# A change to a kernel

A Trainium2 kernel in raw Bass. Each change is traced through the code before it is run; then its result is given, and at the end why.

## The inputs

From the reference program:

~~~python
kernel_name = 'mk_decoder_postln_d4_seqx_r8_a9c818'
~~~

The reference program's inputs, by name, type and shape:

~~~text
x: float32 [16, 64, 128]
ctx_1024: float32 [16, 64, 128]
mask_BxSx1_ff1: float32 [16, 64, 1]
mask_BxS2_bk0: bool [16, 64]
mask_SxS2_bk1: bool [64, 64]
mask_Bx1xSxS2_ik1: int32 [16, 1, 64, 64]
L0_attn_Wq_w: float32 [128, 128]
L0_attn_Wq_b: float32 [128]
L0_attn_Wk_w: float32 [128, 128]
L0_attn_Wk_b: float32 [128]
L0_attn_Wv_w: float32 [128, 128]
L0_attn_Wv_b: float32 [128]
L0_attn_Wo_w: float32 [128, 128]
L0_attn_Wo_b: float32 [128]
L0_attn_Ww_w: float32 [16, 128]
L0_attn_Ww_b: float32 [16]
L0_attn_Wr_w: float32 [16, 128]
L0_attn_Wr_b: float32 [16]
L0_xattn_WQ: float32 [128, 128]
L0_xattn_bQ: float32 [128]
L0_xattn_WK: float32 [128, 128]
L0_xattn_bK: float32 [128]
L0_xattn_WV: float32 [128, 128]
L0_xattn_bV: float32 [128]
L0_xattn_WO: float32 [128, 128]
L0_xattn_bO: float32 [128]
L0_ffn_wqkv: float32 [2, 128, 1536]
L0_ffn_q_scale: float32 [2, 64]
L0_ffn_k_scale: float32 [2, 64]
L0_ffn_wo: float32 [2, 512, 128]
L0_ffn_ln_g: float32 [2, 128]
L0_ffn_ln_b: float32 [2, 128]
L0_ffn_w1: float32 [2, 128, 682]
L0_ffn_b1: float32 [2, 682]
L0_ffn_w2: float32 [2, 341, 128]
L0_ffn_b2: float32 [2, 128]
L1_attn_W_qkv: float32 [384, 128]
L1_xattn_Wq: float32 [128, 128]
L1_xattn_bq: float32 [128]
L1_xattn_Wk: float32 [128, 128]
L1_xattn_bk: float32 [128]
L1_xattn_Wv: float32 [128, 128]
L1_xattn_bv: float32 [128]
L1_xattn_Wo: float32 [128, 128]
L1_xattn_bo: float32 [128]
L1_ffn_scores: float32 [512, 8]
L1_ffn_expert_weights: float32 [512, 2]
L1_ffn_top_experts: int32 [512, 2]
L1_ffn_w1: float32 [128, 1024]
L1_ffn_w2: float32 [1024, 128]
L2_attn_W_in: float32 [128, 128]
L2_attn_b_in: float32 [128]
L2_attn_W_out: float32 [128, 128]
L2_attn_b_out: float32 [128]
L2_attn_decay: float32 []
L2_attn_mix: float32 []
L2_xattn_Wqkv: float32 [128, 384]
L2_xattn_bqkv: float32 [384]
L2_xattn_Wo: float32 [128, 128]
L2_xattn_bo: float32 [128]
L2_ffn_w_router: float32 [16, 128]
L2_ffn_gate_up_proj: float32 [16, 128, 512]
L2_ffn_down_proj: float32 [16, 256, 128]
L2_ffn_w_gate: float32 [256, 128]
L2_ffn_w_up: float32 [256, 128]
L2_ffn_w_down: float32 [128, 256]
L3_attn_W_q: float32 [128, 128]
L3_attn_W_k: float32 [128, 128]
L3_attn_W_v: float32 [128, 128]
L3_attn_W_o: float32 [128, 128]
L3_attn_b_o: float32 [128]
L3_attn_rel_emb: float32 [511, 8]
L3_xattn_Wq: float32 [128, 128]
L3_xattn_Wk: float32 [128, 128]
L3_xattn_Wv: float32 [128, 128]
L3_xattn_Wo: float32 [128, 128]
L3_ffn_Wg: float32 [8, 128]
L3_ffn_W1: float32 [8, 128, 512]
L3_ffn_b1: float32 [8, 512]
L3_ffn_W2: float32 [8, 512, 128]
L3_ffn_b2: float32 [8, 128]
~~~

## The kernel

This version passes the check below. Parts that the changes do not touch are left out, as marked.

~~~python
from contextlib import ExitStack
import numpy as np
import concourse.bass as bass
from concourse import mybir
ALU = mybir.AluOpType
ACT = mybir.ActivationFunctionType
F32 = mybir.dt.float32
I32 = mybir.dt.int32
U8 = mybir.dt.uint8
BF16 = mybir.dt.bfloat16
AX = mybir.AxisListType
P = 128
B, S = 16, 64
TOK = B * S
HALF = TOK // 2
NB = HALF // S
NT = HALF // P
HID = int(P * 4 * 2 / 3)
CH = [(0, 128), (128, 128), (256, HID - 256)]
EPS = 1e-5
BIG = 3e38
NE2, NF2 = 16, 256
NE3, NF3 = 8, 512
ATT = ["x0", "a1", "x1", "x2", "a3", "x3"]
FIRST = [("Aw", 416), ("Ab", 416), ("ident", 128), ("blocks", 128), ("seq_of", 8), ("neghalf", 1)]
REST = [("Ao", 128), ("Abo", 128), ("fold", 64), ("par16", 2), ("par32", 2), ("pair16", 8), ("quad16", 4), ("quad32", 8),
        ("causal", 64), ("not_first", 512), ("down16", 16), ("down8", 8), ("cosq", 64), ("sinq", 64),
        ("cosk", 64), ("sink", 64)]
for _a in ATT:
    REST += [(f"{_a}.q", 128), (f"{_a}.k", 128), (f"{_a}.v", 128), (f"{_a}.o", 128),
             (f"{_a}.bq", 1), (f"{_a}.bk", 1), (f"{_a}.bv", 128), (f"{_a}.bo", 128)]
for _l in range(2):
    REST += [(f"f{_l}.b1a", 3), (f"f{_l}.b1g", 3), (f"f{_l}.b2", 1), (f"f{_l}.g", 1), (f"f{_l}.b", 1),
             (f"f{_l}.qs", 64), (f"f{_l}.ks", 64), (f"f{_l}.qsr", 64), (f"f{_l}.ksr", 64)]
REST += [("ema.in", 128), ("ema.out", 128), ("ema.bin", 1), ("ema.bout", 128),
         ("decay", 1), ("mix", 1), ("e2.r", 16), ("e2.g", 256), ("e2.u", 256), ("e2.d", 256),
         ("e3.r", 8), ("e3.b1", 32), ("e3.b2", 128), ("rel", 64)]
EARLY = []
for _l in range(2):
    EARLY += [(f"f{_l}.wqkv", 1536), (f"f{_l}.wo", 512), (f"f{_l}.w1", 2 * HID), (f"f{_l}.w2", 384)]
EARLY += [("g.w1", 1024), ("g.w2", 1024)]
def columns(names):
    at, n = {}, 0
    for name, w in names:
        at[name] = (n, w)
        n += w
    return at, n
class Tally:
    def __init__(self):
        self.count = {}
    def __call__(self, sem, n=1):
        self.count[id(sem)] = self.count.get(id(sem), 0) + n
        return self.count[id(sem)]
    def now(self, sem):
        return self.count.get(id(sem), 0)
ATT_STEPS = {"project": 0, "kv": -0.01, "scores": 1.91, "turn": 2.92, "values": 3.93, "fold": 5.24,
             "residual": 6.22, "finish": 7.26}
REL_STEPS = {"project": 0, "kv": -0.01, "rel": 1.01, "scores": 4.64, "turn": 5.65, "values": 6.66, "fold": 7.97,
             "residual": 8.95, "finish": 9.99}
TAIL_STEPS = {"back": 0, "residual": 1.0, "finish": 2.72}
EMA_STEPS = {"mix": 0, "inner": 1.01, "back": 2.02, "residual": 3.03, "finish": 4.04}
CONTEXT_EARLY = (3.0, 1.0)
GAP = 1.37
SHIFT = {("dve", "finish"): -0.5, ("dve", "project"): 0.24, ("act", "turn"): -0.03, ("pool", "project"): -0.3,
# ... lines 65 to 82 left out
def lagged(steps, n):
    for i in range(n + len(steps)):
        for lag, step in enumerate(steps):
            if 0 <= i - lag < n:
                yield step, i - lag
LOCAL_STEPS = {"rotate": -0.01, "turn_qk": 0.7, "scores": 2.01, "soft": 3.02, "turn": 4.03, "values": 5.04,
               "out": 6.05, "shift": 6.79, "stats": 8.07, "norm": 9.38, "up": 10.39, "down": 11.4}
BETWEEN_STEPS = {"again": 12.41, "feed": 13.12}
LOCAL_SHIFT = {("dve", "stats"): -0.6, ("dve", "up"): 0.3, ("act", "values"): -0.3, ("pool", "stats"): -0.3}
def local_order(layer, engine):
    steps = LOCAL_STEPS | (BETWEEN_STEPS if layer == 0 else {})
    return [(step, t) for _, step, t in sorted(
        (t + after + LOCAL_SHIFT.get((engine, step), 0), step, t) for step, after in steps.items() for t in range(NT))]
MIX0 = ["project", "scale", "state", "mix"]
def decoder(nc, small, early, xperm, xtok, ctxT, mrow, mcol, mtok, pad_rows, att_rows, ik_rows, exw,
# ... lines 98 to 101 left out
    scratch = nc.dram_tensor("rel_scratch", (NB, P * 512), F32, kind="Internal")
    with ExitStack() as ctx:
        def sb(name, shape, dt=F32):
            return ctx.enter_context(nc.sbuf_tensor(name, shape, dt))
        def sem(name):
            return ctx.enter_context(nc.semaphore(name))
        W = sb("W", [P, width])
        big = sb("big", [P, ewidth + NT * 1024])
        pairs = sb("pairs", [P, 8, HALF])
        X = sb("X", [P, NT, P])
        X1 = sb("X1", [P, NT, P])
        XB = sb("XB", [P, NT, P])
        XT = sb("XT", [P, HALF])
        HT = sb("HT", [P, NB, S])
        CT = sb("CT", [P, HALF])
        Q = sb("Q", [P, NB, 2, S])
        VX = sb("VX", [P, NT, 8, 34])
        VX32 = sb("VX32", [P, NT, 16, 18])
        sm = sb("sm", [P, 4, 512])
        mx = sb("mx", [P, 4, 8])
        pr = sb("pr", [P, 2, 8, 2, S])
        pT = sb("pT", [P, 2, 8, P])
        rs = sb("rs", [P, 2, 8, 2])
        ON = sb("ON", [P, NT, 2, P])
        oT = sb("oT", [P, 2, P])
        cap = sb("cap", [P, 3, NB, S])
        bkm = sb("bkm", [P, 6, 16])
        relp = sb("relp", [P, 8, S])
        rot = sb("rot", [P, 2, 4, S])
        m_row = sb("m_row", [P, NB, S])
        m_col = sb("m_col", [P, NB])
        m_tok = sb("m_tok", [P, NT])
        m_pad = sb("m_pad", [P, NB, S], U8)
        m_att = sb("m_att", [P, S], U8)
        m_ik = sb("m_ik", [P, NB, S], I32)
        ew2 = sb("ew2", [P, NT, 2])
        ew = sb("ew", [P, NT])
        omix = sb("omix", [P, 1])
        res = sb("res", [P, 2, P])
        st = sb("st", [P, 2, 6])
        mv = sb("mv", [P, 2, 2])
        veps = sb("veps", [P, 2, 1])
        rstd = sb("rstd", [P, 2, 1])
        YF = sb("YF", [P, HALF])
        G = sb("G", [P, 4, HALF])
# ... lines 147 to 158 left out
        QM = sb("QM", [P, 4, 2, 2, S])
        PM = sb("PM", [P, 4, 2, P])
        HS = sb("HS", [P, 2, 2, S])
        ss = sb("ss", [P, NT, 16])
        rn = sb("rn", [P, NT, 16])
        def w(name, a=0, b=None):
            o, n = at[name]
            return W[:, o + a:o + (n if b is None else b)]
        def early_w(name, a=0, b=None):
            o, n = eat[name]
            return big[:, o + a:o + (n if b is None else b)]
        M1, M2 = pairs[:, 0:4, :], pairs[:, 4:8, :]
        RAW = big[:, ewidth:ewidth + NT * 1024].rearrange("p (t i n) -> p t i n", t=NT, i=2)
        KT = [pT[:, 1, 0:4, :], pT[:, 1, 4:8, :]]
# ... lines 173 to 175 left out
        VS = G
        RB = [QM[:, 0:2].rearrange("p a b c q -> p (a b c q)"), QM[:, 2:4].rearrange("p a b c q -> p (a b c q)"),
# ... lines 178 to 180 left out
        def room(a, n, pattern, **k):
            return big[:, a:a + n].rearrange(pattern, **k)
        XP = big[:, 7424:7424 + TOK]
        Z = room(512, 832, "p (j n) -> p j n", j=2)
        SQ = room(1536, 512, "p (j n) -> p j n", j=2)
        RN = room(2048, 64, "p (j n) -> p j n", j=2)
        SS = room(2112, 64, "p (j n) -> p j n", j=2)
        SG = room(2176, 64, "p (j n) -> p j n", j=2)
        QK = room(2304, 512, "p (j n) -> p j n", j=2)
        VW = room(2816, 256, "p (j n) -> p j n", j=2)
        VJ = room(3072, 2048, "p (j s n) -> p j s n", j=2, s=8)
        AM = room(5120, 2048, "p (j s n) -> p j s n", j=2, s=8)
        QTp = room(7168, 256, "p (j n) -> p j n", j=2)
        gu_w = room(0, 8192, "p (e n) -> p e n", e=NE2)
        dn_w = room(8192, 4096, "p (e c n) -> p e c n", e=NE2, c=2)
        w1_w = room(0, 4096, "p (e n) -> p e n", e=NE3)
        w2_w = room(4096, 4096, "p (e c n) -> p e c n", e=NE3, c=4)
        bank = [ctx.enter_context(nc.psum_tensor(f"bank{i}", [P, 512], F32)) for i in range(8)]
        S0, S1, T0, T1, F0, F1, OB, YB = bank
        first_in = sem("first_in")
        rest_in = sem("rest_in")
        pool_init = sem("pool_init")
        init_pool = sem("init_pool")
        init_dve = sem("init_dve")
        init_act = sem("init_act")
        turn_done = sem("turn_done")
        go_pe, go_act, go_dve, go_pool = (sem(f"go_{e}") for e in ("pe", "act", "dve", "pool"))
        turn_sems = [turn_done]
        def tsem(name):
            q = sem(name)
            turn_sems.append(q)
            return q
        xp_in, x_in, ctx_in, masks_in, ew_in = (tsem(n) for n in ("xp_in", "x_in", "ctx_in", "masks_in", "ew_in"))
        f0_in, f1_in, g_in, e2_in, e3_in = (tsem(n) for n in ("f0_in", "f1_in", "g_in", "e2_in", "e3_in"))
        rel_stored = [tsem(f"rel_stored{i}") for i in range(2)]
        rel_back = [tsem(f"rel_back{i}") for i in range(4)]
        out_sent = tsem("out_sent")
        dma_sems = turn_sems[1:]
        dve_link, act_link, pool_link = tsem("dve_link"), tsem("act_link"), tsem("pool_link")
        (proj_full, qT_full, state_full, mix_full, qv_full, k_full, scored, turned, valued, folded, y_full,
         x_turned, qk_full, rot_full, shifted, restored, normed, up_full, down_full, rel_full, logit_full,
         choice_full, picked, gate_full, o3_full, v2_full, valued2, b2_full) = (tsem(n) for n in (
             "proj_full", "qT_full", "state_full", "mix_full", "qv_full", "k_full", "scored", "turned",
             "valued", "folded", "y_full", "x_turned", "qk_full", "rot_full", "shifted", "restored", "normed",
             "up_full", "down_full", "rel_full", "logit_full", "choice_full", "picked", "gate_full", "o3_full", "v2_full", "valued2",
             "b2_full"))
        (sig_ready, qT_ready, ot_stored, k_split, exped, pt_ready, o_ready, xt_ready, squared, raw_ready, v2_ready, qm_ready,
         kt_ready, pm_ready, ot_ready, hs_ready, h2_ready, act_ready, yf_ready, rel_ready, choice_ready,
         gt_ready) = (tsem(n) for n in (
             "sig_ready", "qT_ready", "ot_stored", "k_split", "exped", "pt_ready", "o_ready", "xt_ready", "squared", "raw_ready",
             "v2_ready", "qm_ready", "kt_ready", "pm_ready", "ot_ready", "hs_ready", "h2_ready", "act_ready",
             "yf_ready", "rel_ready", "choice_ready", "gt_ready"))
        (z_ready, ss_ready, qk_ready, vw_ready, am_ready, qv_split, capped, mx_ready, centered, on_ready,
         var_ready, x_ready, summed, m2_ready, rotated, zr_ready, sum_ready, x1_ready, back_used, hn_ready, h_ready, rel_added, y_used,
         inp_ready, ema_ready, lg_ready, one_ready, xs_ready, xe_ready, o3_used, gap_ready, acc_ready) = (
# ... lines 236 to 252 left out
        BIASED = ("a0", "x0", "x1", "ema", "x2", "a3")
        LAST_NORM = 12 * NT
        def tile(ap, t):
            return ap[:, t * P:(t + 1) * P]
        def PR(t):
            return pr[:, t % 2, 0:4, :, :].rearrange("p h b k -> p (h b k)")
        def keys(u):
            return pairs[:, 0:4, (u % 4) * P:(u % 4 + 1) * P]
        def bc(ap, shape, dim):
            return ap.unsqueeze(dim).to_broadcast(shape)
# ... lines 263 to 265 left out
            def clear(sems):
                for q in sems:
                    sp.sem_clear(q)
            def go():
                for q in (go_pe, go_act, go_dve, go_pool):
                    sp.sem_inc(q, 1)
# ... lines 272 to 325 left out
        def _(pe):
            due = Tally()
            hold = {}
            def fill(b, used_by):
                if b in hold:
                    pe.wait_ge(*hold[b])
                hold[b] = (used_by, due(used_by))
                return bank[b]
            def end_of_turn():
                pe.drain().then_inc(turn_done, 1)
                hold.clear()
                due.count.clear()
            def start_of_turn():
                pe.wait_ge(go_pe, 1)
                pe.sem_clear(go_pe)
# ... lines 341 to 344 left out
            for step, g in lagged(MIX0, 8):
                j = g % 2
                if step == "project":
                    ps = fill(j, z_ready)
                    mm(ps[:, 0:416], tile(XP, g), w("Aw"), start=True, stop=True).then_inc(proj_full, 1)
                if step == "state":
                    pe.wait_ge(qk_ready, due(qk_ready))
                    pe.transpose(fill(2, qT_ready)[:, 0:P], QK[:, j, 0:P], ident).then_inc(qT_full, 1)
                    pe.wait_ge(vj_ready, due(vj_ready))
                    for h in range(2):
# ... lines 355 to 365 left out
            end_of_turn()
            def x_to_features(src, t, b=6):
                pe.transpose(fill(b, xt_ready)[:, 0:P], src[:, t, :], ident).then_inc(x_turned, 1)
            def chain(*stages):
                at_ = {}
                for name, step, u, t, s_ in chain_order(stages, "pe"):
                    a = att.get(name)
                    if a:
                        wide = a["heads"] == 16
                        V, blk = (VX, 34) if wide else (VX32, 18)
                        src = CT if a["ctx"] else XT
                    if step == "inner":
                        pe.wait_ge(inp_ready, due(inp_ready))
                        mm(fill(4, act_ready)[:, 0:P], w("ema.in"), tile(YF, t), start=True, stop=True).then_inc(up_full, 1)
                    if step == "back":
                        ps = fill(7, y_used)
                        if name == "a0":
                            mm(ps[:, 0:P], tile(OTh, t), w("Ao"), start=True, stop=True).then_inc(y_full, 1)
                        elif name == "ema":
                            pe.wait_ge(ema_ready, due(ema_ready))
                            mm(ps[:, 0:P], tile(G[:, 1, :], t), w("ema.out"), start=True, stop=True).then_inc(y_full, 1)
                        else:
                            pe.transpose(ps[:, 0:P], tile(YF, t), ident).then_inc(y_full, 1)
                    if step == "kv":
                        if a["ctx"]:
                            pe.wait_ge(ctx_in, 16)
                        else:
                            pe.wait_ge(xt_ready, at_["x", t])
                        mm(fill(5, k_split)[:, 0:P], w(f"{name}.k"), tile(src, t), start=True, stop=True).then_inc(k_full, 1)
                        at_["k", u] = due.now(k_split)
                        if s_ == 0:
                            mm(fill(4, qv_split)[:, 0:P], tile(src, t), w(f"{name}.v"), start=True,
                               stop=True).then_inc(qv_full, 1)
                    if step == "project" and s_ == 0:
                        pe.wait_ge(xt_ready, at_["x", t])
                        mm(fill(4, qv_split)[:, 0:P], w(f"{name}.q"), tile(XT, t), start=True,
                           stop=True).then_inc(qv_full, 1)
                        at_["q", t] = due.now(qv_split)
                    if step == "rel":
                        pe.wait_ge(qv_split, at_["q", t])
                        for b in range(2):
                            mm(fill(6 + b, rel_ready)[:, :], Q[:, 2 * t + b, :, :].rearrange("p c q -> p (c q)"),
                               relp[:, :, :].rearrange("p h k -> p (h k)"), start=True, stop=True).then_inc(rel_full, 1)
                    if step == "scores":
                        pe.wait_ge(qv_split, at_["q", t])
                        pe.wait_ge(k_split, at_["k", u])
                        freed = {None: centered, "rel": rel_added}.get(a["mask"], capped)
                        ps = [fill(r, freed) for r in range(2)]
# ... lines 414 to 421 left out
                    if step == "turn":
                        pe.wait_ge(exped, due(exped, 2))
                        for h in range(2):
                            ps = fill(2 + h, pt_ready)
                            for p in range(4):
                                last = pe.transpose(tile(ps, p), pr[:, u % 2, 4 * h + p, :, :].rearrange(
                                    "p b k -> p (b k)"), ident)
                            last.then_inc(turned, 1)
                        at_["p", u] = due.now(pt_ready)
                    if step == "values":
                        pe.wait_ge(pt_ready, at_["p", u])
                        ps = fill(6, on_ready)
                        for p in range(8):
                            last = mm(ps[:, p * blk:(p + 1) * blk], pT[:, u % 2, p, :], V[:, t, 8 * s_ + p, :],
                                      start=True, stop=True)
                        last.then_inc(valued, 1)
                        at_["on", t] = due.now(on_ready)
                    if step == "fold":
                        pe.wait_ge(on_ready, at_["on", t])
                        ps = fill(4, o_ready)
                        for b in range(2):
                            last = mm(ps[:, b * S:(b + 1) * S], ON[:, t, b, :], w("fold"), start=True, stop=True)
                        last.then_inc(folded, 1)
                        at_["o", t] = due.now(o_ready)
                    if step == "residual" and a:
                        pe.wait_ge(o_ready, at_["o", t])
# ... lines 448 to 452 left out
            def first_ffn(l):
# ... lines 454 to 464 left out
                for step, t in local_order(l, "pe"):
# ... lines 466 to 509 left out
                    if step == "shift":
                        pe.wait_ge(x1_ready, o["x", t])
                        pe.transpose(fill(3, hs_ready)[:, 0:P], X1[:, t, :], ident).then_inc(shifted, 1)
                        o["s", t] = due.now(hs_ready)
                    if step == "stats":
                        pe.wait_ge(hs_ready, o["s", t])
                        pe.transpose(fill(3, back_used)[:, 0:P], HS[:, t % 2, :, :].rearrange("p b k -> p (b k)"),
                                     ident).then_inc(restored, 1)
                    if step == "norm":
                        pe.wait_ge(hn_ready, due(hn_ready))
                        pe.transpose(fill(3, h2_ready)[:, 0:P], res[:, t % 2, :], ident).then_inc(normed, 1)
                        o["h2", t] = due.now(h2_ready)
                    if step == "up":
# ... lines 523 to 538 left out
                    if step == "again":
                        pe.wait_ge(yf_ready, o["yf", t])
                        pe.transpose(fill(7, x1_ready)[:, 0:P], tile(YF, t), ident).then_inc(y_full, 1)
                        o["x", t] = due.now(x1_ready)
                    if step == "feed":
# ... lines 544 to 561 left out
            def logits(name, n):
                pe.wait_ge(xt_ready, due.now(xt_ready))
                ps = fill(6, lg_ready)
                for t in range(NT):
                    last = mm(ps[:, t * n:(t + 1) * n], tile(XT, t), w(name), start=True, stop=True)
                last.then_inc(logit_full, 1)
# ... lines 568 to 570 left out
                def up(k):
                    if k == 0:
                        rhs = XT[:, :]
                    else:
                        pe.wait_ge(xe_ready, k)
                        rhs = G[:, k % 2, :]
                    for c in range(2):
                        for i, b in enumerate((4 + c, 2 + c)):
                            ps = fill(b, act_ready if i == 0 else h_ready)
                            lhs = (w("e2.g" if i == 0 else "e2.u", c * P, (c + 1) * P) if k == 0 else
                                   gu_w[:, k - 1, i * NF2 + c * P:i * NF2 + (c + 1) * P])
                            mm(ps[:, :], lhs, rhs, start=True, stop=True).then_inc(up_full, 1)
                    h_at[k] = due.now(h_ready)
                def choose(k):
                    mm(fill(0, xe_ready)[:, :], pick[:, k - 1, :], oneT[:, :], start=True,
                       stop=True).then_inc(picked, 1)
                def down_(k):
                    pe.wait_ge(h_ready, h_at[k])
                    for c in range(2):
                        first, stop = (k == 0 and c == 0), (k == NE2 and c == 1)
                        ps = fill(6, yf_ready) if first else OB
                        lhs = w("e2.d", c * P, (c + 1) * P) if k == 0 else dn_w[:, k - 1, c, :]
                        last = mm(ps[:, :], lhs, sm[:, 2 * (k % 2) + c, :], start=first, stop=stop)
                    if k == NE2:
                        last.then_inc(down_full, 1)
# ... lines 596 to 616 left out
            def top2_ffn():
                logits("e3.r", NE3)
                act_at = {}
                def up(e):
                    for c in range(4):
                        mm(fill(4 + c % 2, act_ready)[:, :], w1_w[:, e, c * P:(c + 1) * P], XT[:, :],
                           start=True, stop=True).then_inc(up_full, 1)
                    act_at[e] = due.now(act_ready)
                def down_(e):
                    pe.wait_ge(act_ready, act_at[e])
                    h = G if e % 2 == 0 else sm
                    ps = fill(2 + e % 2, o3_used)
                    for t in range(NT):
                        for c in range(4):
                            last = mm(tile(ps, t), tile(h[:, c, :], t), w2_w[:, e, c, :],
                                      start=(c == 0), stop=(c == 3))
                    last.then_inc(o3_full, 1)
# ... lines 634 to 637 left out
                for t in range(NT):
                    last = pe.transpose(ps[0:NE3, t * P:(t + 1) * P], gate[:, t, 0:NE3], ident)
                last.then_inc(gate_full, 1)
                pe.wait_ge(*hold[0])
                ps = fill(1, acc_ready)
                for t in range(NT):
                    last = mm(tile(ps, t), tile(gT, t), w("e3.b2")[0:NE3, :], start=True, stop=True)
                last.then_inc(b2_full, 1)
                for e in range(1, NE3 + 1):
                    if e < NE3:
                        up(e)
                    down_(e - 1)
            pe.wait_ge(rest_in, 16)
            pe.wait_ge(init_pool, 1)
            with pe.Fori(0, 2):
                start_of_turn()
                pe.wait_ge(oth_ready, due(oth_ready))
                chain("a0", "x0")
                pe.wait_ge(init_dve, 1)
                pe.wait_ge(init_act, 1)
                first_ffn(0)
                first_ffn(1)
                chain("f1", "a1", "x1")
                gelu_ffn()
                chain("gelu", "ema", "x2")
                top1_ffn()
                chain("top1", "a3", "x3")
# ... lines 665 to 667 left out
        def _(act):
            due = Tally()
            def end_of_turn():
                act.drain().then_inc(turn_done, 1)
                due.count.clear()
            def start_of_turn():
                act.wait_ge(go_act, 1)
                act.sem_clear(go_act)
            def inverse_roots(dst, src):
                act.wait_ge(ss_ready, due(ss_ready))
                act.activation(src, src, ACT.Ln).then_inc(act_link, 1)
                act.wait_ge(act_link, due(act_link))
                act.activation(dst, src, ACT.Exp, scale=-0.5).then_inc(rn_ready, 1)
            act.wait_ge(first_in, 16)
            for step, g in lagged(MIX0, 8):
# ... lines 683 to 696 left out
            def stream_out(t, shifted_too):
                act.wait_ge(x_turned, due(x_turned))
                if shifted_too:
                    src = OB[:, 0:P].rearrange("p (b k) -> p b k", b=2)
                    act.copy(HT[0:S, 2 * t:2 * t + 2, :], src[0:S])
                    act.copy(HT[S:P, 2 * t:2 * t + 2, 1:S], src[S:P, :, 0:S - 1]).then_inc(xt_ready, 1)
                else:
                    act.copy(tile(XT, t), OB[:, 0:P]).then_inc(xt_ready, 1)
            def chain(*stages):
                for name, step, u, t, s_ in chain_order(stages, "act"):
                    a = att.get(name)
                    if step == "inner":
                        act.wait_ge(up_full, due(up_full))
                        act.activation(tile(G[:, 0, :], t), F0[:, 0:P], ACT.Relu, bias=w("ema.bin")).then_inc(act_ready, 1)
                    if step == "kv":
                        act.wait_ge(k_full, due(k_full))
                        quad = w("quad16") if a["heads"] == 16 else w("quad32")
                        for p in range(4):
                            g = 4 * s_ + p
                            last = act.activation(keys(u)[:, p, :], F1[:, 0:P], ACT.Identity,
                                                  bias=bkm[:, a["i"], g:g + 1], scale=quad[:, g:g + 1])
                        last.then_inc(k_split, 1)
                    if step == "rel":
                        for b in (2 * t, 2 * t + 1):
                            act.wait_ge(rel_full, b + 1)
                            if b >= 4:
                                act.wait_ge(rel_stored[b % 2], 16 * ((b - 4) // 2 + 1))
                            act.copy(G[:, b % 4, :], bank[6 + b % 2][:, :]).then_inc(rel_ready, 1)
                    if step == "scores":
# ... lines 726 to 732 left out
                    if step == "turn":
                        for h in range(2):
                            act.wait_ge(turned, due(turned))
                            act.copy(pT[:, u % 2, 4 * h:4 * h + 4, :],
                                     bank[2 + h][:, :].rearrange("p (h n) -> p h n", h=4)).then_inc(pt_ready, 1)
                    if step == "fold":
                        act.wait_ge(folded, due(folded))
                        act.copy(oT[:, t % 2, :], F0[:, 0:P]).then_inc(o_ready, 1)
                    if step == "finish":
                        stream_out(t, name == "x0")
            def output():
                act.wait_ge(down_full, due(down_full))
                act.copy(YF[:, :], OB[:, :]).then_inc(yf_ready, 1)
            def first_ffn(l):
# ... lines 747 to 759 left out
                for step, t in local_order(l, "act"):
# ... lines 761 to 794 left out
                    if step == "shift":
                        act.wait_ge(shifted, due(shifted))
                        src = T1[:, 0:P].rearrange("p (b k) -> p b k", b=2)
                        act.copy(HS[0:S, t % 2, :, :], src[0:S])
                        act.copy(HS[S:P, t % 2, :, 1:S], src[S:P, :, 0:S - 1]).then_inc(hs_ready, 1)
                    if step == "norm":
                        act.wait_ge(normed, due(normed))
# ... lines 802 to 809 left out
                    if step == "down":
                        act.wait_ge(down_full, due(down_full))
                        act.activation(tile(YF, t), OB[:, 0:P], ACT.Identity, bias=w(f"f{l}.b2")).then_inc(yf_ready, 1)
                    if step == "feed":
                        stream_out(t, True)
                due(scored, 2)
            def gelu_ffn():
                for c in range(8):
                    act.wait_ge(up_full, due(up_full))
                    act.activation(G[:, c % 4, :], bank[4 + c % 2][:, :], ACT.Gelu_apprx_tanh).then_inc(act_ready, 1)
                output()
            def top1_ffn():
                def gates(k):
                    for c in range(2):
                        act.wait_ge(up_full, due(up_full))
                        act.activation(sm[:, 2 * (k % 2) + c, :], bank[4 + c][:, :], ACT.Silu).then_inc(act_ready, 1)
                        due(up_full)
# ... lines 827 to 837 left out
            def top2_ffn():
                due(lg_ready)
                def gelus(e):
                    h = G if e % 2 == 0 else sm
                    for c in range(4):
                        act.wait_ge(up_full, due(up_full))
                        act.activation(h[:, c, :], bank[4 + c % 2][:, :], ACT.Gelu,
                                       bias=w("e3.b1", 4 * e + c, 4 * e + c + 1)).then_inc(act_ready, 1)
# ... lines 846 to 848 left out
                act.wait_ge(gate_full, due(gate_full))
                act.copy(gT[:, :], S0[0:NE3, :]).then_inc(gt_ready, 1)
                for e in range(1, NE3):
                    gelus(e)
            act.copy(pick[:, :, :], bc(w("ident")[0:NE2, 0:NE2], [NE2, NE2, P], 2)).then_inc(init_act, 1)
            act.wait_ge(rest_in, 16)
            act.wait_ge(init_pool, 1)
# ... lines 856 to 869 left out
        def _(dve):
            due = Tally()
            def link(ins):
                ins.then_inc(dve_link, 1)
                dve.wait_ge(dve_link, due(dve_link))
            def end_of_turn():
                dve.drain().then_inc(turn_done, 1)
                due.count.clear()
            def start_of_turn():
                dve.wait_ge(go_dve, 1)
                dve.sem_clear(go_dve)
            tt, ts, stt = dve.tensor_tensor, dve.tensor_scalar, dve.scalar_tensor_tensor
            dve.wait_ge(first_in, 16)
            for step, g in lagged(MIX0, 8):
                j = g % 2
                if step == "project":
# ... lines 886 to 891 left out
                    link(dve.tensor_reduce(SS[:, j, :], SQ[:, j, :].rearrange("p (h d) -> p h d", d=8), AX.X,
                                           ALU.add))
                    ts(SS[:, j, :], SS[:, j, :], 1e-24, None, ALU.max).then_inc(ss_ready, 1)
                if step == "scale":
                    dve.wait_ge(rn_ready, g + 1)
                    dve.wait_ge(sig_ready, g + 1)
                    if g >= 2:
                        dve.wait_ge(vj_ready, g - 1)
                        dve.wait_ge(state_full, 2 * g - 2)
                    link(ts(SG[:, j, :], SG[:, j, :], 1.0, None, ALU.add))
                    link(dve.reciprocal(SG[:, j, :], SG[:, j, :]))
                    link(tt(RN[:, j, 0:16], RN[:, j, 0:16], SG[:, j, 16:32], ALU.mult))
# ... lines 904 to 906 left out
                    tt(VW[:, j, :].rearrange("p (h d) -> p h d", d=8),
                       Z[:, j, 256:384].rearrange("p (h d) -> p h d", d=8),
                       bc(SG[:, j, 0:16], [P, 16, 8], 2), ALU.mult).then_inc(vw_ready, 1)
                if step == "state":
                    if g >= 2:
                        dve.wait_ge(mix_full, g - 1)
                    for h in range(2):
                        dve.wait_ge(state_full, 2 * g + h + 1)
                        tt(AM[:, j, 4 * h:4 * h + 4, :], bank[4 + h][:, :].rearrange("p (s n) -> p s n", s=4),
                           bc(w("blocks"), [P, 4, P], 1), ALU.mult).then_inc(am_ready, 1)
            end_of_turn()
            dve.wait_ge(rest_in, 16)
            for name in ATT:
                a = att[name]
                n = a["heads"] // 4
                ts(bkm[:, a["i"], 0:n], w("quad16") if n == 4 else w("quad32"), w(f"{name}.bk"), None, ALU.mult)
            tt(relp[:, :, :], bc(w("rel"), [P, 8, S], 1), bc(w("pair16"), [P, 8, S], 2), ALU.mult)
            for l in range(2):
                for i, (table, scale) in enumerate((("cosq", "qs"), ("sinq", "qsr"), ("cosk", "ks"), ("sink", "ksr"))):
                    tt(rot[:, l, i, :], w(table), w(f"f{l}.{scale}"), ALU.mult)
            ts(w("not_first"), w("not_first"), w("decay"), None, ALU.mult)
            ts(omix[:, :], w("mix"), -1.0, 1.0, ALU.mult, ALU.add).then_inc(init_dve, 1)
            dve.wait_ge(init_dve, 1)
            def stats(src, t):
                link(dve.bn_stats(st[:, t % 2, :], src))
                dve.bn_aggr(mv[:, t % 2, :], st[:, t % 2, :]).then_inc(var_ready, 1)
            def finish(src, t):
                dve.wait_ge(rstd_ready, due(rstd_ready))
                ts(X[:, t, :], src, mv[:, t % 2, 0:1], rstd[:, t % 2, :], ALU.subtract, ALU.mult).then_inc(x_ready, 1)
                due(x_ready)
            def own_norms_done():
                if due.now(x_ready):
                    dve.wait_ge(x_ready, due.now(x_ready))
            def mask_x0():
                dve.wait_ge(masks_in, 16 * 6)
                c0 = cap[:, 0, :, :]
                link(tt(c0, m_row[:, :, :], bc(m_col[:, :], [P, NB, S], 2), ALU.mult))
                link(ts(c0, c0, 0.0, BIG, ALU.is_gt, ALU.mult))
                link(ts(c0, c0, -BIG, 10.0, ALU.add, ALU.mult))
                link(ts(c0, c0, BIG, None, ALU.add))
            def masks_x2_x3():
                c1, c2 = cap[:, 1, :, :], cap[:, 2, :, :]
                link(tt(c1, m_pad[:, :, :], bc(m_att[:, :], [P, NB, S], 1), ALU.max))
                f = sm[:, 0, :].rearrange("p (b k) -> p b k", b=NB)
                link(ts(f, c1, 0.0, BIG, ALU.is_equal, ALU.mult))
                link(stt(c1, c1, -1e9 / att["x2"]["scale"], f, ALU.mult, ALU.add))
                link(ts(f, m_ik[:, :, :], 0.0, -1e9 / att["x3"]["scale"], ALU.is_equal, ALU.mult))
                link(ts(c2, m_ik[:, :, :], 0.0, BIG, ALU.not_equal, ALU.mult))
                link(tt(c2, c2, f, ALU.add))
            def chain(*stages):
# ... lines 957 to 959 left out
                for name, step, u, t, s_ in chain_order(stages, "dve"):
                    a = att.get(name)
                    if a:
                        wide = a["heads"] == 16
                        n = 16 if wide else 8
                        d = n // 2
                        V, blk = (VX, 34) if wide else (VX32, 18)
                        par = w("par16") if wide else w("par32")
                    if step == "mix":
                        dve.wait_ge(xt_ready, XT_BEFORE_EMA - NT + t + 1)
                        x, y = tile(XT, t), tile(YF, t)
                        link(ts(y, x, w("mix"), None, ALU.mult))
                        x, y = (v.rearrange("p (b k) -> p b k", b=2) for v in (x, y))
                        stt(y[:, :, 1:S], x[:, :, 0:S - 1], omix[:, :], y[:, :, 1:S], ALU.mult, ALU.add).then_inc(inp_ready, 1)
                    if step == "inner":
                        dve.wait_ge(act_ready, due(act_ready))
                        dve.tensor_tensor_scan(tile(G[:, 1, :], t), tile(w("not_first"), t), tile(G[:, 0, :], t), 0.0,
                                               ALU.mult, ALU.add).then_inc(ema_ready, 1)
                    if step in ("project", "back") and name in BIASED and s_ == 0:
                        xb_at[name, t] = due(xb_ready)
                    if step == "kv" and s_ == 0:
                        dve.wait_ge(qv_full, due(qv_full))
                        for b in range(2):
                            r = slice(b * S, (b + 1) * S)
                            last = tt(V[r, t, :, b * n:(b + 1) * n], F0[r, 0:P].rearrange("p (h d) -> p h d", d=n),
                                      w(f"{name}.bv")[r].rearrange("p (h d) -> p h d", d=n), ALU.add)
                        last.then_inc(qv_split, 1)
                    if step == "project" and s_ == 0:
                        dve.wait_ge(qv_full, due(qv_full))
                        for c in range(2):
                            last = ts(Q[:, 2 * t:2 * t + 2, c, :], F0[:, 0:P].rearrange("p (b q) -> p b q", b=2),
                                      w(f"{name}.bq"), par[:, c:c + 1], ALU.add, ALU.mult)
                        last.then_inc(qv_split, 1)
                    if step == "scores":
                        if name == "x0" and u == 0:
                            mask_x0()
                        if u % 2 in used:
                            dve.wait_ge(exped, used[u % 2])
                        for b in range(2):
                            slot = 2 * (u % 2) + b
                            dve.wait_ge(scored, due(scored))
                            sc = bank[b][:, :].rearrange("p (h k) -> p h k", h=8)
                            dst = sm[:, slot, :].rearrange("p (h k) -> p h k", h=8)
                            top = mx[:, slot, :]
# ... lines 1004 to 1055 left out
            def first_ffn(l):
                cur = X if l == 0 else XB
                def swapped(t, i):
                    dve.wait_ge(raw_ready, 2 * (NT * l + t) + i + 1)
                    z = RAW[:, t, i, :].rearrange("p (h c d) -> p h c d", h=8, c=2)
                    m = M2[:, (2 * t + i) % 4, :].rearrange("p (h c d) -> p h c d", h=8, c=2)
                    table = rot[:, l, 2 * i + 1, :].rearrange("p (c d) -> p c d", c=2)
                    for c in range(2):
                        last = tt(m[:, :, c, :], z[:, :, 1 - c, :], bc(table[:, c, :], [P, 8, 32], 1), ALU.mult)
                    last.then_inc(m2_ready, 1)
                def rotate(t, i):
                    dve.wait_ge(m1_ready, due(m1_ready))
                    dve.wait_ge(m2_ready, due(m2_ready))
                    tt(RAW[:, t, i, :], M1[:, (2 * t + i) % 4, :], M2[:, (2 * t + i) % 4, :],
                       ALU.add).then_inc(rotated, 1)
# ... lines 1071 to 1081 left out
                dve.wait_ge(summed, due(summed, 2 * NT))
                ts(ss[:, :, :], ss[:, :, :], 1e-24, None, ALU.max).then_inc(ss_ready, 1)
                for step, t in local_order(l, "dve"):
                    if step == "rotate":
# ... lines 1086 to 1129 left out
            def gelu_ffn():
                masks_x2_x3()
                due(act_ready, 8)
                dve.wait_ge(ew_ready, due(ew_ready))
            def choose_first(dst, src, n, table):
                link(dve.tensor_reduce(col[:, 0, :], src, AX.X, ALU.max))
                link(tt(tmp[:, :, 0:n], src, bc(col[:, 0, :], [P, NT, n], 2), ALU.is_equal))
                link(tt(tmp[:, :, 0:n], tmp[:, :, 0:n], bc(table, [P, NT, n], 1), ALU.mult))
                link(dve.tensor_reduce(col[:, 1, :], tmp[:, :, 0:n], AX.X, ALU.max))
                return tt(dst, tmp[:, :, 0:n], bc(col[:, 1, :], [P, NT, n], 2), ALU.is_equal)
            def top1_ffn():
# ... lines 1141 to 1151 left out
                def hidden(k):
                    for c in range(2):
                        dve.wait_ge(act_ready, due(act_ready))
                        dve.wait_ge(up_full, UP_BEFORE_TOP1 + 4 * k + 2 * c + 2)
                        tt(sm[:, 2 * (k % 2) + c, :], bank[2 + c][:, :], sm[:, 2 * (k % 2) + c, :],
                           ALU.mult).then_inc(h_ready, 1)
                def tokens(k):
                    dve.wait_ge(picked, due(picked))
                    tt(G[:, k % 2, :], HT[:, :, :].rearrange("p b k -> p (b k)"), S0[:, :], ALU.mult).then_inc(xe_ready, 1)
                hidden(0)
                dve.wait_ge(xt_ready, XT_BEFORE_EMA + 3 * NT)
# ... lines 1163 to 1203 left out
            XT_BEFORE_EMA = 7 * NT
# ... lines 1205 to 1219 left out
        def _(pool):
            due = Tally()
            def link(ins):
                ins.then_inc(pool_link, 1)
                pool.wait_ge(pool_link, due(pool_link))
            def end_of_turn():
                pool.drain().then_inc(turn_done, 1)
                due.count.clear()
            def start_of_turn():
                pool.wait_ge(go_pool, 1)
                pool.sem_clear(go_pool)
# ... lines 1231 to 1254 left out
            def norms(n=NT):
                for t in range(n):
                    rstds(t)
            def rstds(t):
                pool.wait_ge(var_ready, due(var_ready))
                link(ts(veps[:, t % 2, :], mv[:, t % 2, 1:2], EPS, None, ALU.add))
                tt(rstd[:, t % 2, :], veps[:, t % 2, :], half, ALU.pow).then_inc(rstd_ready, 1)
# ... lines 1262 to 1320 left out
            with pool.Fori(0, 2) as it:
# ... lines 1322 to 1332 left out
                tt(ew[:, :].unsqueeze(2), ew2[:, :, 0:1], ew2[:, :, 1:2], ALU.add).then_inc(ew_ready, 1)
                chain("gelu", "ema", "x2")
                chain("top1", "a3", "x3")
                norms()
                end_of_turn()
def tables():
    r = np.arange(P)
    q = r % S
    k = np.arange(S)
    one_hot = lambda a, n: (a[:, None] == np.arange(n)[None, :])
    half = np.arange(0, S, 2, dtype=np.float32)
    inv = (1.0 / 10000.0 ** (half / S)).astype(np.float32)
    pos = np.arange(S, dtype=np.float32)
    f = pos[:, None] * inv[None, :]
    f = np.concatenate([f, f], -1).astype(np.float64)
    base = (half + 0.4 * S) / (1.4 * S)
    power = (pos - S // 2) / (S // 2)
    scale = base[None, :].astype(np.float64) ** power[:, None]
    scale = np.concatenate([scale, scale], -1)
    sign = np.where(np.arange(S) < S // 2, -1.0, 1.0)[None, :]
    two = lambda a: np.concatenate([a, a], 0)
    c = {
        "ident": np.eye(P), "blocks": (r[:, None] // 8 == r[None, :] // 8), "seq_of": one_hot(r // 16, 8),
        "fold": one_hot(q, S), "par16": one_hot(r // 8 % 2, 2), "par32": one_hot(r // 4 % 2, 2),
        "pair16": one_hot(r // 16, 8), "quad16": one_hot(r % S // 16, 4), "quad32": one_hot(r % S // 8, 8),
        "causal": np.where(q[:, None] >= k[None, :], BIG, -1e30),
        "not_first": np.broadcast_to(np.arange(HALF) % S != 0, (P, HALF)),
        "down16": np.broadcast_to(np.arange(16, 0, -1), (P, 16)), "down8": np.broadcast_to(np.arange(8, 0, -1), (P, 8)),
        "cosq": two(np.cos(f) * scale), "sinq": two(np.sin(f) * scale * sign),
        "cosk": two(np.cos(f) / scale), "sink": two(np.sin(f) / scale * sign),
        "neghalf": np.full((P, 1), -0.5),
    }
    return {n: np.ascontiguousarray(v, dtype=np.float32) for n, v in c.items()}
def pack(names, parts):
    out = np.zeros((P, sum(n for _, n in names)), np.float32)
    a = 0
    for name, n in names:
        v = parts[name]
        out[:v.shape[0], a:a + n] = v
        a += n
    return out
def rows(v):
    return np.broadcast_to(v.reshape(1, -1), (P, v.size))
def chunks(v):
    return v.reshape(-1, P, v.shape[-1]).transpose(1, 0, 2).reshape(P, -1)
def kernel(**inputs):
    import concourse.bacc as bacc
    from concourse.bass_utils import run_bass_kernel_spmd as run
    i = {n: np.asarray(v) for n, v in inputs.items()}
    parts = tables()
    cat = np.concatenate
    parts["Aw"] = cat([i[f"L0_attn_W{n}_w"].T for n in "qkvwr"], 1)
    parts["Ab"] = cat([rows(i[f"L0_attn_W{n}_b"]) for n in "qkvwr"], 1)
    parts["Ao"], parts["Abo"] = i["L0_attn_Wo_w"].T, rows(i["L0_attn_Wo_b"])
    none = np.zeros(P, np.float32)
    qkv1, qkv2, b2 = i["L1_attn_W_qkv"].T, i["L2_xattn_Wqkv"], i["L2_xattn_bqkv"]
    mixed = np.arange(P).reshape(2, 2, 4, 8).transpose(1, 0, 2, 3).reshape(P)
    weights = {
        "x0": [i["L0_xattn_W" + n] for n in "QKVO"] + [i["L0_xattn_b" + n] for n in "QKVO"],
        "a1": [qkv1[:, 0:P], qkv1[:, P:2 * P], qkv1[:, 2 * P:], np.eye(P, dtype=np.float32)] + [none] * 4,
        "x1": [i["L1_xattn_W" + n] for n in "qkvo"] + [i["L1_xattn_b" + n] for n in "qkvo"],
        "x2": [qkv2[:, 0:P][:, mixed], qkv2[:, P:2 * P][:, mixed], qkv2[:, 2 * P:], i["L2_xattn_Wo"], b2[0:P][mixed],
               b2[P:2 * P][mixed], b2[2 * P:], i["L2_xattn_bo"]],
        "a3": [i["L3_attn_W_" + n] for n in "qkvo"] + [none] * 3 + [i["L3_attn_b_o"]],
        "x3": [i["L3_xattn_W" + n].T for n in "qkvo"] + [none] * 4,
    }
    for a, (q, k, v, o, bq, bk, bv, bo) in weights.items():
        parts.update({f"{a}.q": q, f"{a}.k": k, f"{a}.v": v, f"{a}.o": o, f"{a}.bq": bq[:, None],
                      f"{a}.bk": bk[:, None], f"{a}.bv": rows(bv), f"{a}.bo": rows(bo)})
    swap = cat([np.arange(S // 2, S), np.arange(S // 2)])
    fill = np.zeros(3 * P - HID, np.float32)
    for l in range(2):
        b1 = i["L0_ffn_b1"][l]
        w2 = cat([i["L0_ffn_w2"][l], np.zeros((3 * P - HID, P), np.float32)], 0)
        parts.update({
            f"f{l}.b1a": cat([b1[:HID], fill]).reshape(3, P).T, f"f{l}.b1g": cat([b1[HID:], fill]).reshape(3, P).T,
            f"f{l}.b2": i["L0_ffn_b2"][l][:, None], f"f{l}.g": i["L0_ffn_ln_g"][l][:, None],
            f"f{l}.b": i["L0_ffn_ln_b"][l][:, None],
            f"f{l}.qs": rows(i["L0_ffn_q_scale"][l]), f"f{l}.ks": rows(i["L0_ffn_k_scale"][l]),
# ... lines 1412 to 1414 left out
    parts.update({
# ... lines 1416 to 1419 left out
        "e2.d": chunks(i["L2_ffn_w_down"].T), "e3.r": i["L3_ffn_Wg"].T,
        "e3.b1": i["L3_ffn_b1"].reshape(NE3 * 4, P).T, "e3.b2": i["L3_ffn_b2"],
        "rel": np.tile(i["L3_attn_rel_emb"][0:S].T, (16, 1)),
    })
# ... lines 1424 to 1444 left out
    for n, a in arrays.items():
        arrays[n] = a = np.ascontiguousarray(a)
        args.append(nc.dram_tensor(n, a.shape, mybir.dt.from_np(a.dtype), kind="ExternalInput").ap())
    y = nc.dram_tensor("y", (B, S, P), F32, kind="ExternalOutput").ap()
# ... lines 1449 to 1452 left out
~~~

## The check

Each version is built for the chip and then run in the instruction-level simulator with its race detector on. The run must end, and the outputs must be finite and agree with the reference within bounds. A version can fail by a data race, a semaphore race, a deadlock, NaN or inf, wrong values, a read of memory that it has not written, or a refusal by the build. The simulator fills memory that was never written with NaN and refuses most reads of bytes that still belong to an earlier tile. The race detector takes semaphore waits and drains, with what follows from them, as order. Queue order serves between TensorE's matmuls and transposes, except in the row-tile case below; on another engine it does not order a compute instruction's write after an earlier compute instruction's read, whatever the distance. It also counts as data races, when nothing orders them, two engines on one PSUM bank and 32-partition quadrant, reads included; two matmuls from different row tiles of one tiling mode into one bank and quadrant; and two Pool instructions in which different Q7 cores both read or both write the same 16 partitions, the cores being counted from each operand's start partition. A wait on an engine's compute instruction covers its earlier compute instructions. Most reads of SBUF or PSUM bytes last written under another tensor's name are refused, padding included.

## Change 1, to the kernel above

~~~diff
--- before.py
+++ after.py
@@ -23,7 +23,7 @@
 NE3, NF3 = 8, 512
 ATT = ["x0", "a1", "x1", "x2", "a3", "x3"]
 FIRST = [("Aw", 416), ("Ab", 416), ("ident", 128), ("blocks", 128), ("seq_of", 8), ("neghalf", 1)]
-REST = [("Ao", 128), ("Abo", 128), ("fold", 64), ("par16", 2), ("par32", 2), ("pair16", 8), ("quad16", 4), ("quad32", 8),
+REST = [("Ao", 128), ("Abo", 128), ("fold", 64), ("par16", 2), ("par32", 2), ("pair16", 8), ("pair32", 16),
         ("causal", 64), ("not_first", 512), ("down16", 16), ("down8", 8), ("cosq", 64), ("sinq", 64),
         ("cosk", 64), ("sink", 64)]
 for _a in ATT:
@@ -127,6 +127,10 @@
         cap = sb("cap", [P, 3, NB, S])
         bkm = sb("bkm", [P, 6, 16])
         relp = sb("relp", [P, 8, S])
+        quad16 = sb("quad16", [P, 4])
+        quad32 = sb("quad32", [P, 8])
+        mixed = sb("mixed", [P, 3, P])
+        x2b = sb("x2b", [P, 2])
         rot = sb("rot", [P, 2, 4, S])
         m_row = sb("m_row", [P, NB, S])
         m_col = sb("m_col", [P, NB])
@@ -203,6 +207,9 @@
         init_pool = sem("init_pool")
         init_dve = sem("init_dve")
         init_act = sem("init_act")
+        mixed_ready = sem("mixed_ready")
+        mixed_full = sem("mixed_full")
+        quad_ready = sem("quad_ready")
         turn_done = sem("turn_done")
         go_pe, go_act, go_dve, go_pool = (sem(f"go_{e}") for e in ("pe", "act", "dve", "pool"))
         turn_sems = [turn_done]
@@ -391,14 +398,14 @@
                             pe.wait_ge(ctx_in, 16)
                         else:
                             pe.wait_ge(xt_ready, at_["x", t])
-                        mm(fill(5, k_split)[:, 0:P], w(f"{name}.k"), tile(src, t), start=True, stop=True).then_inc(k_full, 1)
+                        mm(fill(5, k_split)[:, 0:P], w(f"{name}.k") if wide else mixed[:, 2, :], tile(src, t), start=True, stop=True).then_inc(k_full, 1)
                         at_["k", u] = due.now(k_split)
                         if s_ == 0:
                             mm(fill(4, qv_split)[:, 0:P], tile(src, t), w(f"{name}.v"), start=True,
                                stop=True).then_inc(qv_full, 1)
                     if step == "project" and s_ == 0:
                         pe.wait_ge(xt_ready, at_["x", t])
-                        mm(fill(4, qv_split)[:, 0:P], w(f"{name}.q"), tile(XT, t), start=True,
+                        mm(fill(4, qv_split)[:, 0:P], w(f"{name}.q") if wide else mixed[:, 1, :], tile(XT, t), start=True,
                            stop=True).then_inc(qv_full, 1)
                         at_["q", t] = due.now(qv_split)
                     if step == "rel":
@@ -432,7 +439,8 @@
                         pe.wait_ge(pt_ready, at_["p", u])
                         ps = fill(6, on_ready)
                         for p in range(8):
-                            last = mm(ps[:, p * blk:(p + 1) * blk], pT[:, u % 2, p, :], V[:, t, 8 * s_ + p, :],
+                            last = mm(ps[:, p * blk:(p + 1) * blk], pT[:, u % 2, p, :],
+                                      V[:, t, 8 * s_ + p, :],
                                       start=True, stop=True)
                         last.then_inc(valued, 1)
                         at_["on", t] = due.now(on_ready)
@@ -648,6 +656,10 @@
                         up(e)
                     down_(e - 1)
             pe.wait_ge(rest_in, 16)
+            pe.wait_ge(mixed_ready, 1)
+            for j, name in enumerate(("x2.bq", "x2.bk")):
+                last = mm(S0[:, j:j + 1], mixed[:, 0, :], w(name), start=True, stop=True)
+            last.then_inc(mixed_full, 1)
             pe.wait_ge(init_pool, 1)
             with pe.Fori(0, 2):
                 start_of_turn()
@@ -710,7 +722,7 @@
                         act.activation(tile(G[:, 0, :], t), F0[:, 0:P], ACT.Relu, bias=w("ema.bin")).then_inc(act_ready, 1)
                     if step == "kv":
                         act.wait_ge(k_full, due(k_full))
-                        quad = w("quad16") if a["heads"] == 16 else w("quad32")
+                        quad = quad16 if a["heads"] == 16 else quad32
                         for p in range(4):
                             g = 4 * s_ + p
                             last = act.activation(keys(u)[:, p, :], F1[:, 0:P], ACT.Identity,
@@ -916,10 +928,20 @@
                            bc(w("blocks"), [P, 4, P], 1), ALU.mult).then_inc(am_ready, 1)
             end_of_turn()
             dve.wait_ge(rest_in, 16)
+            for j, name in enumerate(("ident", "x2.q", "x2.k")):
+                last = dve.tensor_copy(mixed[:, j, :].rearrange("p (s r n) -> p s r n", s=2, r=2),
+                                       w(name).rearrange("p (r s n) -> p s r n", r=2, s=2))
+            last.then_inc(mixed_ready, 1)
+            dve.wait_ge(mixed_full, 1)
+            dve.tensor_copy(x2b[:, :], S0[:, 0:2])
+            tt(quad16[:, :], w("pair16", 0, 4), w("pair16", 4, 8), ALU.add)
+            tt(quad32[:, :], w("pair32", 0, 8), w("pair32", 8, 16), ALU.add).then_inc(quad_ready, 1)
+            dve.wait_ge(quad_ready, 1)
             for name in ATT:
                 a = att[name]
                 n = a["heads"] // 4
-                ts(bkm[:, a["i"], 0:n], w("quad16") if n == 4 else w("quad32"), w(f"{name}.bk"), None, ALU.mult)
+                ts(bkm[:, a["i"], 0:n], quad16[:, :] if n == 4 else quad32[:, :],
+                   w(f"{name}.bk") if n == 4 else x2b[:, 1:2], None, ALU.mult)
             tt(relp[:, :, :], bc(w("rel"), [P, 8, S], 1), bc(w("pair16"), [P, 8, S], 2), ALU.mult)
             for l in range(2):
                 for i, (table, scale) in enumerate((("cosq", "qs"), ("sinq", "qsr"), ("cosk", "ks"), ("sink", "ksr"))):
@@ -988,7 +1010,7 @@
                         dve.wait_ge(qv_full, due(qv_full))
                         for c in range(2):
                             last = ts(Q[:, 2 * t:2 * t + 2, c, :], F0[:, 0:P].rearrange("p (b q) -> p b q", b=2),
-                                      w(f"{name}.bq"), par[:, c:c + 1], ALU.add, ALU.mult)
+                                      w(f"{name}.bq") if wide else x2b[:, 0:1], par[:, c:c + 1], ALU.add, ALU.mult)
                         last.then_inc(qv_split, 1)
                     if step == "scores":
                         if name == "x0" and u == 0:
@@ -1354,7 +1376,7 @@
     c = {
         "ident": np.eye(P), "blocks": (r[:, None] // 8 == r[None, :] // 8), "seq_of": one_hot(r // 16, 8),
         "fold": one_hot(q, S), "par16": one_hot(r // 8 % 2, 2), "par32": one_hot(r // 4 % 2, 2),
-        "pair16": one_hot(r // 16, 8), "quad16": one_hot(r % S // 16, 4), "quad32": one_hot(r % S // 8, 8),
+        "pair16": one_hot(r // 16, 8), "pair32": one_hot(r // 8, 16),
         "causal": np.where(q[:, None] >= k[None, :], BIG, -1e30),
         "not_first": np.broadcast_to(np.arange(HALF) % S != 0, (P, HALF)),
         "down16": np.broadcast_to(np.arange(16, 0, -1), (P, 16)), "down8": np.broadcast_to(np.arange(8, 0, -1), (P, 8)),
@@ -1386,13 +1408,12 @@
     parts["Ao"], parts["Abo"] = i["L0_attn_Wo_w"].T, rows(i["L0_attn_Wo_b"])
     none = np.zeros(P, np.float32)
     qkv1, qkv2, b2 = i["L1_attn_W_qkv"].T, i["L2_xattn_Wqkv"], i["L2_xattn_bqkv"]
-    mixed = np.arange(P).reshape(2, 2, 4, 8).transpose(1, 0, 2, 3).reshape(P)
     weights = {
         "x0": [i["L0_xattn_W" + n] for n in "QKVO"] + [i["L0_xattn_b" + n] for n in "QKVO"],
         "a1": [qkv1[:, 0:P], qkv1[:, P:2 * P], qkv1[:, 2 * P:], np.eye(P, dtype=np.float32)] + [none] * 4,
         "x1": [i["L1_xattn_W" + n] for n in "qkvo"] + [i["L1_xattn_b" + n] for n in "qkvo"],
-        "x2": [qkv2[:, 0:P][:, mixed], qkv2[:, P:2 * P][:, mixed], qkv2[:, 2 * P:], i["L2_xattn_Wo"], b2[0:P][mixed],
-               b2[P:2 * P][mixed], b2[2 * P:], i["L2_xattn_bo"]],
+        "x2": [qkv2[:, 0:P], qkv2[:, P:2 * P], qkv2[:, 2 * P:], i["L2_xattn_Wo"], b2[0:P], b2[P:2 * P], b2[2 * P:],
+               i["L2_xattn_bo"]],
         "a3": [i["L3_attn_W_" + n] for n in "qkvo"] + [none] * 3 + [i["L3_attn_b_o"]],
         "x3": [i["L3_xattn_W" + n].T for n in "qkvo"] + [none] * 4,
     }
~~~

### Trace

1. Hunks in order.
   - REST drops `quad16` (4) and `quad32` (8) and gains `pair32` (16).
   - Four SBUF tensors are added: `quad16` [P,4], `quad32` [P,8], `mixed` [P,3,P], `x2b` [P,2].
   - Three semaphores are added: `mixed_ready`, `mixed_full`, `quad_ready`.
   - PE `kv` and `project` take `mixed[:, 2, :]` and `mixed[:, 1, :]` when not `wide`. The `values` matmul is only reflowed.
   - PE prelude: two N=1 matmuls into `S0` columns 0 and 1.
   - ACT `kv` takes its scale from the new tensors.
   - DVE prelude: three copies, one PSUM copy, two adds, and a new `bkm` source.
   - DVE `project` takes `x2b[:, 0:1]` when not `wide`.
   - Host: the `pair32` table is added, and the x2 permutation is removed.

2. Are the quad tables unchanged in value? `"pair16": one_hot(r // 16, 8)`, and `tt(quad16[:, :], w("pair16", 0, 4), w("pair16", 4, 8), ALU.add)` adds columns c and c+4. Row 70 has r//16 = 4, so column 0 is 1; the old r%64//16 = 6//16 = 0 agrees. Row 127 gives 7, so column 3; the old value 63//16 = 3 agrees. For `pair32`, row 70 gives 8, so column 0, and the old 6//8 = 0; row 127 gives 15, so column 7, and the old 63//8 = 7. `w(name, a, b)` slices `o + a:o + b`, so the halves are right.

3. Does the copy perform the old permutation? The old `reshape(2,2,4,8).transpose(1,0,2,3)` puts source column 64a+32b+n at position 64b+32a+n. The destination view `"p (s r n) -> p s r n"` has address 64s+32r+n; the source view `"p (r s n) -> p s r n"` has address 64r+32s+n. Both views list p, s, r, n, so the copy is not an identity. Position 32 (s=0, r=1, n=0) receives source 64; the old `mixed[32]` was 64. Position 64 receives 32. Both agree.

4. Is the bias permuted in the same direction, not the inverse? The Trainium skill's TensorE page states that a matmul computes lhsT.T @ rhs. `mixed[:, 0, :]` holds ident's columns permuted, so entry [p,i] is 1 where p = mixed[i]. The product is b[mixed[i]], as the host made it. Swapping a and b is its own inverse too, so direction could not hurt. Column 0 is bq and column 1 is bk; `x2b[:, 0:1]` goes to `project` and `x2b[:, 1:2]` to `bkm`.

5. Is "not wide" the same set as x2? `att` is left out. The geometry answers: for 32 heads, `keys` group g = 4*s_+p takes rows 64h+32s_+8p, while V is indexed `8 * s_ + p` with p standing for 4h+p, that is natural rows 64s_+32h+8p. This mismatch needs exactly the permutation, and the passing host code gave it to x2 alone. A second 32-head attention without it would already have mispaired its heads. So the non-wide branch is x2 only. `wide` is reassigned whenever `a` is true, before each use, so interleaved stages do not leak.

6. The matmuls into S0: `mm(S0[:, j:j + 1], mixed[:, 0, :], w(name), start=True, stop=True)`. The second start clears bits over the bank; the skill's PSUM page says that clears bits and keeps data, so column 0 survives and nothing accumulates afterwards. Operands are fp32 [128,128] and [128,1] from SBUF with output in PSUM, which is legal.

7. Could S0 still be read from MIX0? Its last writes were `fill(j, z_ready)` with j=0, for g up to 6. PE waits `mixed_ready` 1, whose increment sits on the third DVE copy, after DVE's MIX0 work and `dve.drain()`. Any DVE reader is therefore finished. An ACT reader would lie in omitted lines, but the bank's release semaphore in the existing code is `z_ready` alone. Pool has no PSUM access.

8. Next the other side: `dve.tensor_copy(x2b[:, :], S0[:, 0:2])` against PE's next write of S0. `hold` has no entry for bank 0, because the prelude matmuls bypass `fill`. Suspicion: x0 `scores` writes `bank[0]` before `pe.wait_ge(init_dve, 1)`, which stands after `chain("a0", "x0")`. Does anything order it? `scores` first does `pe.wait_ge(qv_split, at_["q", t])`, and `qv_split` is raised by DVE steps issued after the DVE prelude's `dve.wait_ge(quad_ready, 1)`. A wait on those covers the earlier copy. Before it, the printed steps of a0 and x0 use banks 4, 5, 6 and 7. That lone missing hold causes no conflict.

9. DVE read-after-write. The skill's VectorE page warns that a same-engine read-after-write needs a semaphore. `x2b` and `quad16` are written, then `quad32` carries `.then_inc(quad_ready, 1)`, then `dve.wait_ge(quad_ready, 1)`, then the `bkm` loop reads all three. The wait covers the two earlier writes. The `mixed` copies are read only by PE, behind `mixed_ready`.

10. Does ACT read the new quads safely? Its first `kv` reads `quad16[:, g:g + 1]` and `bkm[:, a["i"], g:g + 1]` in one instruction. DVE writes `bkm` after the quads, so whatever orders `bkm` before ACT orders the quads as well. ACT's lines 856 to 869, where such a wait would be, are not printed; the unchanged `bkm` dependency already rests on them.

11. Is there a wait cycle? DVE waits `rest_in`, copies, then waits `mixed_full`. PE waits `rest_in` and `mixed_ready`, multiplies, then waits `init_pool`. PE reaches this point without needing any DVE prelude result but `mixed_ready`; DVE needs only PE's two matmuls. Each semaphore rises once, stands outside `turn_sems` and outside the loop, so neither `clear` nor the second turn touches it. `mixed_full` is raised only on the second matmul, to 1.

12. Stale names: the printed `w("quad16")` and `w("quad32")` uses are all replaced, host `mixed` has no printed use left, and `pair32` is in both REST and `tables()`.

13. Space. New bytes per partition: 16+32+1536+8 = 1592, plus 4 more W columns = 16, so 1608. The printed tensors come to about 193 KB, `big` being 12372 floats and W, if it holds FIRST and REST, 8854. Lines 147 to 158 hide further tensors such as `pick`, `oneT` and `gT`, perhaps 15 KB, against about 212,992 B usable. The total cannot be formed, and the growth is small; a residual build risk remains.

14. Weighing: permutation, tables, ordering and waits all close. The riskiest new access is DVE's read of `S0[:, 0:2]` against PE's first `scores`, closed by `pe.wait_ge(qv_split, at_["q", t])`. The remaining doubt is SBUF space with its hidden part. The forecast is that the version will pass.

Verdict before the run: it passes the check (chance of passing: 86 in 100).

### Result

The version passed the check. It also gave the right result on a Trainium2 chip.

## Why change 1 passed

A near version failed with a data race:

~~~text
RaceCondition: Single-core race (core 0)
READ(quad16) without proper synchronization with prior op WRITE(quad16) which is DVE instruction #85, but this READ is only synchronized with DVE instructions through #83.
Prior Instruction I-4371 : DVE TensorTensor wait:S[dve_link]>=1 out=[dt.float32@quad16_set:[[4, 128], [1, 4]]] in=[dt.float32@W_set+1421:[[8854, 128], [1, 4]], dt.float32@W_set+1425:[[8854, 128], [1, 4]]] op=AluOpType.add 
[cut]
~~~

From that version to this one:

~~~diff
--- before.py
+++ after.py
@@ -210,4 +210,5 @@
         mixed_ready = sem("mixed_ready")
         mixed_full = sem("mixed_full")
+        quad_ready = sem("quad_ready")
         turn_done = sem("turn_done")
         go_pe, go_act, go_dve, go_pool = (sem(f"go_{e}") for e in ("pe", "act", "dve", "pool"))
@@ -440,5 +441,5 @@
                         for p in range(8):
                             last = mm(ps[:, p * blk:(p + 1) * blk], pT[:, u % 2, p, :],
-                                      V[:, t, p if wide else 8 * (p // 4) + 4 * s_ + p % 4, :],
+                                      V[:, t, 8 * s_ + p, :],
                                       start=True, stop=True)
                         last.then_inc(valued, 1)
@@ -933,7 +934,8 @@
             last.then_inc(mixed_ready, 1)
             dve.wait_ge(mixed_full, 1)
-            link(dve.tensor_copy(x2b[:, :], S0[:, 0:2]))
+            dve.tensor_copy(x2b[:, :], S0[:, 0:2])
             tt(quad16[:, :], w("pair16", 0, 4), w("pair16", 4, 8), ALU.add)
-            link(tt(quad32[:, :], w("pair32", 0, 8), w("pair32", 8, 16), ALU.add))
+            tt(quad32[:, :], w("pair32", 0, 8), w("pair32", 8, 16), ALU.add).then_inc(quad_ready, 1)
+            dve.wait_ge(quad_ready, 1)
             for name in ATT:
                 a = att[name]
~~~

The riskiest place is the DVE prelude between `end_of_turn()` and the loop. The `bkm` loop there reads `quad16`, `quad32` and `x2b` just after the same engine wrote them. Issue order does not make such a read safe; the check takes semaphore waits and drains as order.

The line that keeps it right is the `quad32` add's `.then_inc(quad_ready, 1)` with `dve.wait_ge(quad_ready, 1)`. `quad_ready` comes from plain `sem(...)`, so it stays out of `turn_sems`, starts at 0 and has one increment, which covers the earlier DVE writes.

The near version used `link`, that is `dve_link`, made by `tsem`. MIX0 has already raised `dve_link`, and `end_of_turn()` clears only the Python count, so the next targets are 1 and 2 again. Nothing printed makes DVE wait for the counter to be zeroed before `start_of_turn()`. Old increments can therefore meet those waits.

The message agrees: the `quad16` add is DVE #85, it carries `dve_link>=1`, and the read is ordered only through #83. The message does not print the reader; it is likely the DVE `bkm` multiply. The other hunk of the diff, the index into `V` in the `values` matmul, touches neither `quad16` nor a wait, so it has no part in this race. The deciding rule, that a wait does not order an engine's work issued after the increments that meet its count, follows from the code and the message.

The trace in hindsight. The forecast was right. Steps 9 and 11 decided it: step 9 found the `quad_ready` wait covering all three writes, and step 11 noted that the new semaphores stand outside `turn_sems`, which is what `dve_link` lacks. Step 10 rested on left-out ACT lines, and step 5 inferred the 32-head set without seeing `att`. The pass settles the space doubt of step 13, and in the simulator the order of ACT's reads of `quad16` and `quad32`; the chip run gave the right result too.

To carry over. When same-engine work is added between a phase's end and the next phase's start, check whether its semaphore is recycled per phase: if the expected count restarts while the counter may still hold old increments, the wait may order none of the new work; a semaphore used once avoids this.
